# A change to a kernel

A Trainium2 kernel in raw Bass. Each change is traced through the code before it is run; then its result is given, and at the end why.

## The inputs

From the reference program:

~~~python
kernel_name = 'mk_adaln_d2_jaxref_r4_1e0c80'
~~~

The reference program's inputs, by name, type and shape:

~~~text
L0_attn_x: float32 [2, 2048, 256]
L0_attn_Wqkv: float32 [256, 768]
L0_attn_Wproj: float32 [256, 256]
L0_attn_lambda_q1: float32 [128]
L0_attn_lambda_k1: float32 [128]
L0_attn_lambda_q2: float32 [128]
L0_attn_lambda_k2: float32 [128]
L0_ffn_W: float32 [256, 256]
L0_ffn_b: float32 [256]
L0_ffn_V_r: float32 [256, 32]
L0_ffn_C: float32 [256, 32]
L0_c: float32 [2, 256]
L0_wmod: float32 [256, 1536]
L1_attn_w_qkv: float32 [384, 256]
L1_attn_w_out: float32 [256, 128]
L1_attn_b_out: float32 [256]
L1_ffn_attn_mask: bool [1024, 1024]
L1_ffn_Wg: float32 [256, 16]
L1_ffn_Wq: float32 [16, 256, 64]
L1_ffn_bq: float32 [16, 64]
L1_ffn_Wkv: float32 [16, 256, 128]
L1_ffn_bkv: float32 [16, 128]
L1_ffn_Wo: float32 [16, 64, 256]
L1_ffn_bo: float32 [256]
L1_ffn_ln_g: float32 [256]
L1_ffn_ln_b: float32 [256]
L1_c: float32 [2, 256]
L1_wmod: float32 [256, 1536]
~~~

## The kernel

This version passes the check below. Parts that the changes do not touch are left out, as marked.

~~~python
import math
from contextlib import ExitStack
import numpy as np
import concourse.bass as bass
from concourse import mybir
ALU = mybir.AluOpType
ACT = mybir.ActivationFunctionType
AX = mybir.AxisListType
F32 = mybir.dt.float32
BF16 = mybir.dt.bfloat16
P = 128
B, S, D = 2, 2048, 256
HD = 16
KV = 8
QH = 4
GROUPS = B * KV
ROWS = S // KV
C = 512
NJ = S // C
TB = C // P
# ... lines 21 to 27 left out
EPS = 1e-5
LAMBDA_INIT = 0.8 - 0.6 * math.exp(-0.3)
INNER = 128
# ... lines 31 to 55 left out
WPARTS = 6
# ... lines 57 to 112 left out
class Turns:
    def __init__(self, i, turns=1, n=0):
        self.i, self.turns, self.n = i, turns, n
    def __add__(self, k):
        return Turns(self.i, self.turns, self.n + k)
    def __sub__(self, k):
        return self + -k
    def __mul__(self, k):
        return Turns(self.i, self.turns * k, self.n * k)
    __radd__, __rmul__ = __add__, __mul__
def upto(count):
    return count.i * count.turns + count.n if isinstance(count, Turns) else count
LEAD_TURN = {A_LAST[j] + 4: j for j in NEXT}
HEAD_DMAS = QH + 1
BLOCKS = 2 * D // HD
PACK_DMAS = (QH + 2) * sum(len(parts) for parts in PARTS_Q)
# ... lines 129 to 136 stand in the diff
        def ps(name, shape, dt=F32):
            return ctx.enter_context(nc.psum_tensor(name, shape, dt))
        def sem(name):
            return sems.enter_context(nc.semaphore(name))
        identb = sb("identb", [P, P], BF16)
        cmod = sb("cmod", [P, 2, 2, GROUPS])
        pick = sb("pick", [P, 2, P], BF16)
        future = sb("future", [P, 2, P], BF16)
# ... lines 145 to 151 stand in the diff
        probs = sb("probs", [P, P_RING, QH, C])
        xg = sb("xg", [P, 2, D])
        xhat = sb("xhat", [P, 2, D])
        stats = sb("stats", [P, 2, 6])
        mv = sb("mv", [P, 2, 2])
# ... lines 157 to 163 stand in the diff
        m_part = sb("m_part", [P, 2, QH, TB, NJ])
        m_max = sb("m_max", [P, QH, TB])
        m_neg = sb("m_neg", [P, QH, 2, TB], BF16)
        m_minus = sb("m_minus", [P, QH, TB])
        zeros = sb("zeros", [P, QH, TB])
        m_rows = sb("m_rows", [32, P], BF16)
        o_sb = sb("o_sb", [P, C])
        o_rl = sb("o_rl", [P, TB, QH])
        o_w = sb("o_w", [P, TB, QH])
        o_rows = sb("o_rows", [P, C])
        o_sc = sb("o_sc", [P, TB * QH * HD])
        cT = sb("cT", [P, 2, 2, B])
        cE = sb("cE", [P, 8])
        cS = sb("cS", [P, 2, 2, B])
# ... lines 178 to 184 stand in the diff
        a_bank = [ps(f"a_bank{i}", [P, C]) for i in range(A_RING)]
        b_bank = [ps(f"b_bank{i}", [P, C]) for i in range(B_RING)]
        acc = ps("acc", [P, C])
        misc = b_bank[B_RING - 1]
        scratch = [nc.dram_tensor(f"scratch{i}", [ROWS * 3 * D], F32, kind="Internal").ap() for i in range(2)]
# ... lines 190 to 194 left out
        ln_step, m_step, m_negated, o_inverted = sem("ln_step"), sem("m_step"), sem("m_negated"), sem("o_inverted")
        x_loaded, stats_ready, rstd_ready, xhat_ready = sem("x_loaded"), sem("stats_ready"), sem("rstd_ready"), sem("xhat_ready")
        misc_filled = sem("misc_filled")
        hT_ready, rows_ready, rows_out, heads_in, v_in = (sem("hT_ready"), sem("rows_ready"), sem("rows_out"),
# ... lines 199 to 223 left out
        def _(sp):
# ... lines 225 to 248 left out
            def heads_from_dram(n, buf):
                sp.wait_ge(rows_out, 48 * (n + 1))
                if n:
                    sp.wait_ge(parts_ready, n)
# ... lines 253 to 257 left out
                sp.dma_start(headT[HD * QH:HD * (QH + 1), :].rearrange("e (a b r) -> e a b r", a=QH, b=BLOCKS // QH),
                             k.rearrange("(b e a r) -> e a b r", b=BLOCKS // QH, e=HD, a=QH)).then_inc(heads_in, 16)
            def pack(n, buf, steps_done):
                if steps_done is not None:
                    sp.wait_ge(pv_done, upto(START + steps_done))
                    sp.wait_ge(parts_ready, upto(n + 1))
                for p in range(3):
                    if steps_done is None:
                        sp.wait_ge(*((part0_ready, PIECES), (rest_ready, 2 * ROUND_AT), (parts_ready, 1))[p])
                    for n2 in range(2):
                        for r, (pq, pk) in enumerate(zip(PARTS_Q[n2], PARTS_K[n2])):
                            for side in range(2 if pk == p else 0):
                                at = HALF * side + HD * r
                                sp.dma_start(k_pack[buf][at:at + HD, n2, :], part[p][HD * QH:HD * (QH + 1), :]).then_inc(packs_in, 16)
                            for h in range(QH if pq == p else 0):
                                at = HALF * (h % 2) + HD * r
                                sp.dma_start(q_pack[buf][at:at + HD, h // 2, n2, :], part[p][HD * h:HD * (h + 1), :]).then_inc(packs_in, 16)
                sp.dma_start(v_tile[buf][:, :, 0:HD], regions(buf)[2].rearrange("(t p d) -> p t d", p=P, d=HD)).then_inc(v_in[buf], 16)
            def maxima_rows(count, buf, j):
                sp.wait_ge(m_copied, upto(count))
                for h in range(QH):
                    at = HALF * (h % 2) + SMALL
                    sp.dma_start(q_pack[buf][at:at + 2, h // 2, 1, C * j:C * (j + 1)], m_rows[2 * TB * h:2 * TB * (h + 1), :]) \
# ... lines 281 to 284 left out
            sp.wait_ge(pool_consts, POOL_CONSTS)
            pack(0, 0, None)
            heads_from_dram(1, 1)
            maxima_rows(1, 0, 0)
# ... lines 289 to 294 stand in the diff
                    pack(g + 1, 1 - par, STEPS * g)
                maxima_rows(4 * g + 3, par, 2)
                if more:
# ... lines 298 to 300 left out
                if g + 1 < GROUPS:
# ... lines 302 to 304 left out
        def _(pool):
# ... lines 306 to 344 left out
            def inverse_deviation(n):
# ... lines 346 to 348 left out
                pool.tensor_tensor(rstd[:, :], veps[:, :], expo[:, 0:2], ALU.pow).then_inc(rstd_ready, 1)
# ... lines 350 to 363 left out
            def negate(m):
# ... lines 365 to 367 left out
                pool.tensor_tensor(m_neg[:, :, 0, :], zeros[:, :, :], m_max[:, :, :], ALU.subtract).then_inc(m_negated, 1)
                pool.tensor_tensor(m_minus[:, :, :], zeros[:, :, :], m_max[:, :, :], ALU.subtract).then_inc(m_negated, 1)
                pool.wait_ge(m_negated, 2 * m + 2)
                pool.tensor_tensor(m_neg[:, :, 1, :], m_minus[:, :, :], m_neg[:, :, 0, :], ALU.subtract).then_inc(m_ready, 1)
# ... lines 372 to 383 left out
                                   pattern=[[0, QH]] + [[0, blocks]] * (blocks > 1) + [[1, P]],
                                   channel_multiplier=-1).then_inc(b_masked, 2)
            def pair(n):
# ... lines 387 to 393 stand in the diff
                if n:
                    pool.wait_ge(o_added, n)
                pool.tensor_tensor(o_w[:, :, :], o_rl[:, :, :], signs[:, :, :], ALU.mult).then_inc(o_weighed, 1)
                pool.wait_ge(o_weighed, n + 1)
                pool.tensor_tensor(o, o_rows[:, :].rearrange("p (t h e) -> p t h e", t=TB, h=QH)[:, :, :, 0:HD],
                                   o_w[:, :, :].unsqueeze(3).broadcast_to([P, TB, QH, HD]), ALU.mult).then_inc(o_scaled, 1)
                pool.wait_ge(o_scaled, n + 1)
                pool.tensor_tensor(dst, halves[:, :, :, 0, :], halves[:, :, :, 1, :], ALU.add).then_inc(o_added, 1)
            for n in range(TAIL):
# ... lines 403 to 405 left out
                if g + 2 < GROUPS and s == DEVIATION_AT:
# ... lines 407 to 416 left out
        def _(dve):
            dve.wait_ge(act_consts, 1)
            dve.tensor_scalar(cE[:, :], cE[:, :], 1.0, None, ALU.add).then_inc(dve_step, 1)
# ... lines 420 to 422 left out
            dve.tensor_tensor(cS[:, :, :, :].rearrange("p l k b -> p (l k b)"), cT[:, :, :, :].rearrange("p l k b -> p (l k b)"),
                              cE[:, :], ALU.mult).then_inc(dve_step, 1)
# ... lines 425 to 428 left out
            def normalise(n):
                dve.wait_ge(x_loaded, upto(16 * (n + 1)))
                for r in range(2):
                    dve.bn_stats(stats[:, r, :], xg[:, r, :]).then_inc(ln_step, 1)
# ... lines 433 to 438 left out
            def centre(n):
                dve.wait_ge(rstd_ready, upto(n + 1))
                if not (isinstance(n, int) and n == 0):
                    dve.wait_ge(hT_ready, upto(2 * n))
                dve.tensor_scalar(xhat[:, 0, :], xg[:, 0, :], mv[:, 0, 0:1], rstd[:, 0:1], ALU.subtract, ALU.mult)
                dve.tensor_scalar(xhat[:, 1, :], xg[:, 1, :], mv[:, 1, 0:1], rstd[:, 1:2], ALU.subtract, ALU.mult) \
                    .then_inc(xhat_ready, 1)
# ... lines 446 to 554 left out
        def _(act):
# ... lines 556 to 559 left out
            def shift_rows(n, no, misc=misc):
# ... lines 561 to 563 left out
                for k in range(2):
                    ins = act.activation(hT[:, k, :], misc[:, 2 * P * k:2 * P * (k + 1)], ACT.Identity,
                                         bias=cmod[:, 0, k, bass.ds(upto(n), 1)], scale=cmod[:, 1, k, bass.ds(upto(n), 1)])
# ... lines 567 to 635 left out
        def _(pe):
# ... lines 637 to 790 left out
            for n in range(TAIL):
# ... lines 792 to 803 left out
                for use in uses_at(n):
# ... lines 805 to 808 left out
                    if what == "W":
                        project(k // WPARTS, k % WPARTS, bank)
                    if what == "M":
                        turn_maxima(k, bank)
                    if what == "O":
# ... lines 814 to 841 stand in the diff
        fT = sb("fT", [P, B, 2, 2, P])
        st = sb("st", [P, 2, B, 2, 6])
# ... lines 844 to 909 stand in the diff
                        pool.wait_ge(x1_made, upto(2 * n + b + 1))
# ... lines 911 to 942 stand in the diff
                    dve.bn_stats(st[:, which, b, k, :], src(k)).then_inc(ln_step[which][b], 2)
                dve.wait_ge(ln_step[which][b], upto(8 * n + 4))
# ... lines 945 to 951 stand in the diff
                                            ALU.subtract, ALU.mult)
                ins.then_inc(xh_made[which][b], 1)
# ... lines 954 to 959 stand in the diff
                        dve.tensor_tensor(x1[:, b, :, :], bank[b][0][:, :].rearrange("p (k d) -> p k d", k=2), slot(n, b), ALU.add) \
                            .then_inc(x1_made, 1)
                        moments(n, 0, b, lambda k: x1[:, b, k, :], x1_made)
                    for b in range(B):
                        centre(n, 0, b, lambda k: x1[:, b, k, :], f_turned)
                if bb:
                    m = n - 1
                    for b in range(B):
                        dve.wait_ge(f_made, upto(2 * m + b + 1))
                        dve.wait_ge(x1b_made, upto(2 * m + b + 1))
# ... lines 970 to 998 stand in the diff
                        act.wait_ge(f_turned, upto(2 * m + b + 1))
                        for k in range(2):
                            ins = act.activation(fT[:, b, k, :, :].rearrange("p c q -> p (c q)"), bank[b][3][:, D * k:D * (k + 1)],
                                                 ACT.Identity, bias=colmod[:, 2, k, b:b + 1], scale=colmod[:, 3, k, b:b + 1])
                        ins.then_inc(f_taken, 1)
                if c:
                    m = n - 2
                    for b in range(B):
                        act.wait_ge(h_turned, upto(2 * m + b + 1))
                        for k in range(2):
                            ins = act.activation(h1T[:, b, k, :].rearrange("p (c n) -> p n c", n=NB)[:, bass.ds(upto(m), 1), :],
# ... lines 1010 to 1062 stand in the diff
                                ins = pe.transpose(bank[b][3][:, P * (2 * k + cc):P * (2 * k + cc + 1)],
                                                   xh[:, 0, b, cc, P * k:P * (k + 1)], ident[:, :])
# ... lines 1065 to 1080 stand in the diff
                                ins = pe.transpose(bank[b][2][:, P * (2 * k + cc):P * (2 * k + cc + 1)],
                                                   xh[:, 1, b, cc, P * k:P * (k + 1)], ident[:, :])
                        ins.then_inc(h_turned, 1)
# ... lines 1084 to 1097 stand in the diff
        def sb(name, shape, dt=F32):
            return ctx.enter_context(nc.sbuf_tensor(name, shape, dt))
        def sem(name):
            return sems.enter_context(nc.semaphore(name))
        NT = S // P
        PT_RING = 4
        qkT = sb("qkT", [P, B, 2, S])
        p1 = sb("p1", [P, 2, S])
# ... lines 1106 to 1125 left out
        before = [sum(chunks[:u]) for u in range(N + 1)]
# ... lines 1127 to 1133 left out
        def region(u):
            first = 0 if u % 2 == 0 else 5 - chunks[u]
# ... lines 1136 to 1143 left out
        def _(pe):
# ... lines 1145 to 1174 left out
            def turn(n):
                u, g = GROUPS_OF_KEYS[n]
                pe.wait_ge(exped, n + 1)
                wait_for_bank(("keys", n))
                for k in range(width(u, g) // P):
                    at = C * g + P * k
                    ins = pe.transpose(bank_of(("keys", n))[:, P * k:P * (k + 1)], p1[:, u % 2, at:at + P], ident[:, :])
                ins.then_inc(turned, 1)
# ... lines 1183 to 1210 left out
        def _(dve):
# ... lines 1212 to 1229 left out
            def scale(u):
# ... lines 1231 to 1245 left out
        def _(act):
# ... lines 1247 to 1249 left out
            def exponential(u, g):
# ... lines 1251 to 1256 left out
                act.activation(p1[:, u % 2, C * g:C * g + w], region(u)[:, C * g:C * g + w], ACT.Exp, bias=nm[:, u % 2:u % 2 + 1],
                               scale=INNER ** -0.5, accum_out=ls[:, u % 2, g:g + 1]).then_inc(exped, 1)
# ... lines 1259 to 1282 left out
def layer1_out(nc, sems, keep, aoT, out):
    rowmod, x2, woT, last_rows = keep
    with ExitStack() as ctx:
        def sb(name, shape, dt=F32):
            return ctx.enter_context(nc.sbuf_tensor(name, shape, dt))
        def sem(name):
            return sems.enter_context(nc.semaphore(name))
        NB = S // ROWS
# ... lines 1291 to 1299 left out
        mv = sb("mv3", [P, 2, B, 2, 2])
        ve = sb("ve3", [P, 2, B, 2])
        rs = sb("rs3", [P, 2, B, 2])
        half = sb("half3", [P, 2])
        eps = sb("eps3", [P, 2])
        zero = sb("zero", [P, 2])
        minus = sb("minus", [P, 2, B, 2])
        shift = sb("shift", [P, 2, B, 2])
        res = sb("res", [P, B, 2, D])
        bank = [ctx.enter_context(nc.psum_tensor(f"o_bank{b}", [P, C], F32)) for b in range(B)]
        consts, staged, projected, x3_made, x3b_made = (sem("consts3"), sem("staged"), sem("projected"), sem("x3_made"),
                                                        sem("x3b_made"))
        ln_step = [[sem(f"s3_{n}{b}") for b in range(B)] for n in range(2)]
        ve_made = [[sem(f"ve3_{n}{b}") for b in range(B)] for n in range(2)]
        rs_made = [[sem(f"rs3_{n}{b}") for b in range(B)] for n in range(2)]
# ... lines 1315 to 1318 left out
        def run(eng, turn):
            turn(0, True, False, False)
            turn(1, True, True, False)
            turn(2, True, True, True)
            with eng.Fori(3, NB - 1) as n:
                turn(Turns(n), True, True, True)
            turn(NB - 1, True, True, True)
            turn(NB, False, True, True)
            turn(NB + 1, False, False, True)
        def wait_over(eng, s, count):
            if not (isinstance(count, int) and count <= 0):
                eng.wait_ge(s, upto(count))
# ... lines 1331 to 1349 left out
        def _(act):
            def centre(n, which, b, dst, src, done):
                act.wait_ge(rs_made[which][b], upto(n + 1))
                for k in range(2):
                    ins = act.activation(dst[:, b, k, :], src[:, b, k, :], ACT.Identity, bias=shift[:, which, b, k:k + 1],
                                         scale=rs[:, which, b, k:k + 1])
                ins.then_inc(done, 1)
            def stage(n):
                for b in range(B):
                    wait_over(act, projected, 2 * n + b - 1)
                    act.activation(ao[:, b, :].unsqueeze(1), aoT[:, b, bass.ds(upto(n), 1), :], ACT.Copy).then_inc(staged, 1)
            stage(0)
            def turn(n, a, bb, c):
                if a and (not isinstance(n, int) or n + 1 < NB):
                    stage(n + 1)
                if a:
                    for b in range(B):
                        wait_over(act, hs_made, 2 * n + b - 1)
                        centre(n, 0, b, hn, x3, hn_made)
                if bb:
                    for b in range(B):
                        wait_over(act, yg_made[b], n - 1)
                        centre(n - 1, 1, b, yn, h2, yn_made)
            run(act, turn)
        @block.tensor
        def _(pe):
            pe.wait_ge(consts, 4)
            def turn(n, a, bb, c):
                if a:
                    for b in range(B):
                        pe.wait_ge(staged, upto(2 * n + b + 1))
                        wait_over(pe, x3_made, 2 * n + b - 1)
                        for k in range(2):
                            cols = bank[b][:, D * k:D * (k + 1)]
                            pe.matmul(cols, ao[:, b, P * k:P * (k + 1)], woT[:, b, :], start=True, stop=False)
                            ins = pe.matmul(cols, one[0:1, :], last_rows[0:1, 0, b, :], start=False, stop=True)
                        ins.then_inc(projected, 1)
            run(pe, turn)
        @block.gpsimd
        def _(pool):
# ... lines 1390 to 1394 left out
            def deviation(n, which, b):
                pool.wait_ge(ln_step[which][b], upto(8 * n + 8))
                pool.tensor_tensor(ve[:, which, b, :], mv[:, which, b, :, 1], eps[:, :], ALU.add).then_inc(ve_made[which][b], 1)
                pool.tensor_tensor(minus[:, which, b, :], zero[:, :], mv[:, which, b, :, 0], ALU.subtract).then_inc(ve_made[which][b], 1)
                pool.wait_ge(ve_made[which][b], upto(3 * n + 2))
                pool.tensor_tensor(rs[:, which, b, :], ve[:, which, b, :], half[:, :], ALU.pow).then_inc(ve_made[which][b], 1)
                pool.wait_ge(ve_made[which][b], upto(3 * n + 3))
                pool.tensor_tensor(shift[:, which, b, :], minus[:, which, b, :], rs[:, which, b, :], ALU.mult) \
                    .then_inc(rs_made[which][b], 1)
            def turn(n, a, bb, c):
                if a:
                    for b in range(B):
                        deviation(n, 0, b)
                if bb:
                    for b in range(B):
                        deviation(n - 1, 1, b)
                    gain(pool, n - 1, 0)
                if a:
                    for b in range(B):
                        pool.wait_ge(hn_made, upto(2 * n + b + 1))
                        wait_over(pool, h2_made, 2 * n + b - 1)
                        pool.tensor_tensor(hs[:, b, :, :], hn[:, b, :, :], rowmod[:, 4, b, :].unsqueeze(1).broadcast_to([P, 2, D]),
                                           ALU.mult).then_inc(hs_made, 1)
            run(pool, turn)
        @block.vector
        def _(dve):
            def moments(n, which, src, made):
# ... lines 1422 to 1425 left out
                for b in range(B):
                    dve.wait_ge(ln_step[which][b], upto(8 * n + 4))
                    for k in range(2):
                        dve.bn_aggr(mv[:, which, b, k, :], st[:, which, b, k, :]).then_inc(ln_step[which][b], 2)
            def turn(n, a, bb, c):
# ... lines 1431 to 1439 left out
                if c:
                    for b in range(B):
# ... lines 1442 to 1446 left out
                        dve.tensor_tensor(res[:, b, :, :], slot(o, b), yg[:, b, :, :], ALU.add).then_inc(res_made, 1)
                if a:
                    for b in range(B):
                        dve.tensor_tensor(slot(n, b), x3[:, b, :, :], last_rows[:, 2, b, :].unsqueeze(1).broadcast_to([P, 2, D]),
                                          ALU.add).then_inc(x3b_made, 1)
                if bb:
                    for b in range(B):
                        dve.wait_ge(hs_made, upto(2 * m + b + 1))
                        wait_over(dve, yn_made, 2 * m + b - 1)
                        dve.tensor_tensor(h2[:, b, :, :], hs[:, b, :, :], rowmod[:, 3, b, :].unsqueeze(1).broadcast_to([P, 2, D]),
                                          ALU.add).then_inc(h2_made, 1)
                    moments(m, 1, h2, h2_made)
            run(dve, turn)
def adaln_kernel(nc, x, Wqkv, Wproj, lq1, lk1, lq2, lk2, fW, fb, fV, fC, c0, wmod0, w_qkv, w_out, b_out,
                 ln_g, ln_b, c1, wmod1, out):
    with ExitStack() as sems, ExitStack() as ctx:
        def sb(name, shape):
            return ctx.enter_context(nc.sbuf_tensor(name, shape, F32))
        ident = sb("ident", [P, P])
# ... lines 1466 to 1481 stand in the diff
        layer1_out(nc, sems, (rowmod, x2, woT, last_rows), aoT, out)
_INS = ["L0_attn_x", "L0_attn_Wqkv", "L0_attn_Wproj", "L0_attn_lambda_q1", "L0_attn_lambda_k1", "L0_attn_lambda_q2",
        "L0_attn_lambda_k2", "L0_ffn_W", "L0_ffn_b", "L0_ffn_V_r", "L0_ffn_C", "L0_c", "L0_wmod", "L1_attn_w_qkv",
# ... lines 1485 to 1498 left out
~~~

## The check

Each version is built for the chip and then run in the instruction-level simulator with its race detector on. The run must end, and the outputs must be finite and agree with the reference within bounds. A version can fail by a data race, a semaphore race, a deadlock, NaN or inf, wrong values, a read of memory that it has not written, or a refusal by the build. The simulator fills memory that was never written with NaN and refuses most reads of bytes that still belong to an earlier tile. The race detector takes semaphore waits and drains, with what follows from them, as order. Queue order serves between TensorE's matmuls and transposes, except in the row-tile case below; on another engine it does not order a compute instruction's write after an earlier compute instruction's read, whatever the distance. It also counts as data races, when nothing orders them, two engines on one PSUM bank and 32-partition quadrant, reads included; two matmuls from different row tiles of one tiling mode into one bank and quadrant; and two Pool instructions in which different Q7 cores both read or both write the same 16 partitions, the cores being counted from each operand's start partition. A wait on an engine's compute instruction covers its earlier compute instructions. Most reads of SBUF or PSUM bytes last written under another tensor's name are refused, padding included.

## Change 1, to the kernel above

~~~diff
--- before.py
+++ after.py
@@ -129,8 +129,9 @@
 START = 1
 POOL_CONSTS = 25
 ROW_MODS = [(0, 0, (2, 5), 0), (0, 1, (2, 5), 0), (1, 0, (2, 3), 2), (1, 0, (4, 5), 4), (1, 1, (2, 3), 2), (1, 1, (4, 5), 4)]
-def layer0_attention(nc, sems, keep, x, Wqkv, lq1, lk1, lq2, lk2, c0, wmod0, c1, wmod1):
-    ident, mask_a, colmod, rowmod, attn = keep
+def layer0_attention(nc, sems, keep, early, x, Wqkv, lq1, lk1, lq2, lk2, c0, wmod0, c1, wmod1):
+    ident, mask_a, colmod, rowmod, attn, wqkv, qkvT = keep
+    load_weights, w_loaded = early
     with ExitStack() as ctx:
         def sb(name, shape, dt=F32):
             return ctx.enter_context(nc.sbuf_tensor(name, shape, dt))
@@ -145,7 +146,6 @@
         signs = sb("signs", [P, TB, QH])
         starts = sb("starts", [P, 4])
         expo = sb("expo", [P, 8])
-        wqkv = sb("wqkv", [P, 2, 3 * D])
         q_pack = [sb(f"q_pack{i}", [P, QH // 2, 2, S], BF16) for i in range(2)]
         k_pack = [sb(f"k_pack{i}", [P, 2, S], BF16) for i in range(2)]
         v_tile = [sb(f"v_tile{i}", [P, S // P, 32]) for i in range(2)]
@@ -157,7 +157,6 @@
         veps = sb("veps", [P, 2])
         rstd = sb("rstd", [P, 2])
         hT = sb("hT", [P, 2, ROWS])
-        qkvT = sb("qkvT", [P, WPARTS, D])
         headT = sb("headT", [P, S])
         rest = sb("rest", [P, S])
         part = [sb(f"part{i}", [P, S], BF16) for i in range(3)]
@@ -178,7 +177,7 @@
         cSb = sb("cSb", [P, 2, 2, B, P])
         lam_in = sb("lam_in", [P, 4, P])
         lam = sb("lam", [P, 8])
-        wmods = attn[:, :, :, :].rearrange("p g t e -> p (g t e)")[:, 0:6 * D * 4].rearrange(
+        wmods = attn[:, :, :, :].rearrange("p b t e -> p (b t e)")[:, 0:6 * D * 4].rearrange(
             "p (l k n) -> p l k n", l=2, k=2)
         gate_t = (headT, rest)
         products = o_sb[:, 0:2 * P].rearrange("p (l n) -> p l n", l=2)
@@ -289,6 +288,10 @@
             maxima_rows(2, 0, 1)
             for g in range(GROUPS):
                 par, more = g % 2, g + 2 < GROUPS
+                if g == GROUPS - 1:
+                    sp.wait_ge(rows_ready, WPARTS * GROUPS)
+                    sp.wait_ge(rows_out, 48 * GROUPS)
+                    load_weights(sp)
                 if more:
                     load_x(g + 2, g + 2)
                 if g + 1 < GROUPS:
@@ -387,7 +390,7 @@
                 g, j = n // NJ, n % NJ
                 o = o_sc[:, :].rearrange("p (t h e) -> p t h e", t=TB, h=QH)
                 halves = o_sc[:, :].rearrange("p (t a c e) -> p t a c e", t=TB, a=2, c=2)
-                dst = attn[:, g, TB * j:TB * (j + 1), :].rearrange("p t (a e) -> p t a e", a=2)
+                dst = attn[:, g // KV, TB * j:TB * (j + 1), 2 * HD * (g % KV):2 * HD * (g % KV + 1)].rearrange("p t (a e) -> p t a e", a=2)
                 pool.wait_ge(o_inverted, n + 1)
                 if n == 0:
                     pool.wait_ge(lam_step, 7)
@@ -814,28 +817,20 @@
                         turn_output(k, bank)
                 for u in ahead[2:]:
                     score_maxima(u)
-def layer0_out(nc, sems, keep, x, Wproj, fW, fb, fV, fC, w_qkv, w_out, b_out, ln_g, ln_b):
+def layer0_out(nc, sems, keep, weights, w_loaded, x):
     ident, colmod, rowmod, attn, x2, h1T, w1T, woT, last_rows = keep
+    wp, wq_in, wo_in, f_in, rows_in, fv_in, fc_in = weights
     with ExitStack() as ctx:
         def sb(name, shape, dt=F32):
             return ctx.enter_context(nc.sbuf_tensor(name, shape, dt))
         def sem(name):
             return sems.enter_context(nc.semaphore(name))
-        wp = sb("wp", [P, 2, D])
         wp_g = sb("wp_g", [P, B, 2, D])
-        f_in = sb("f_in", [P, 2, D])
-        fv_in = sb("fv_in", [P, 2, 32])
-        fc_in = sb("fc_in", [P, 2, 32])
         fvT = sb("fvT", [32, 2, P])
         fcT = sb("fcT", [32, 2, P])
         w_eff = sb("w_eff", [P, B, 2, D])
-        wq_in = sb("wq_in", [P, 3, D])
-        wo_in = sb("wo_in", [P, 2, P])
-        rows_in = sb("rows_in", [P, 4, D])
         f_bias = sb("f_bias", [P, B, D])
-        o_in = sb("o_in", [P, B, 2, D])
-        aT = sb("aT", [P, B, 2, 2, P])
-        y = sb("y", [P, B, 2, D])
+        mid = sb("mid", [P, B, 2, D])
         x1 = sb("x1", [P, B, 2, D])
         x1b = sb("x1b", [P, B, 2, D])
         xh = sb("xh", [P, 2, B, 2, D])
@@ -844,66 +839,65 @@
         mv = sb("mv2", [P, 2, B, 2, 2])
         ve = sb("ve", [P, 2, B, 2])
         rs = sb("rs", [P, 2, B, 2])
-        half = sb("half", [P, 2])
-        eps = sb("eps", [P, 2])
+        minus = sb("minus2", [P, B, 2])
+        shift = sb("shift2", [P, B, 2])
+        zero = sb("zero2", [P, B, 2])
+        half = sb("half", [P, B, 2])
+        eps = sb("eps", [P, B, 2])
         bank = [[ctx.enter_context(nc.psum_tensor(f"bank{b}{n}", [P, C], F32)) for n in range(4)] for b in range(B)]
-        w_loaded, setup_filled, setup_taken, gated, half_set, x_in = (
-            sem("w_loaded"), sem("setup_filled"), sem("setup_taken"), sem("gated"), sem("half_set"), sem("x_in"))
-        o_copied, a_turned, a_taken, y_made, y_taken, z_made, x1_made, x1b_made = (
-            sem("o_copied"), sem("a_turned"), sem("a_taken"), sem("y_made"), sem("y_taken"), sem("z_made"), sem("x1_made"),
-            sem("x1b_made"))
+        setup_filled, setup_taken, scaled, gated, half_set, x_in = (sem("setup_filled"), sem("setup_taken"), sem("scaled"),
+                                                                    sem("gated"), sem("half_set"), sem("x_in"))
+        mid_made, mid_taken, z_made, x1_made, x1b_made = (sem("mid_made"), sem("mid_taken"), sem("z_made"), sem("x1_made"),
+                                                          sem("x1b_made"))
         f_turned, f_taken, f_made, x2_made, h_turned, h_taken = (sem("f_turned"), sem("f_taken"), sem("f_made"), sem("x2_made"),
                                                                 sem("h_turned"), sem("h_taken"))
         ln_step = [[sem(f"ln_step{n}{b}") for b in range(B)] for n in range(2)]
-        ve_made = [[sem(f"ve_made{n}{b}") for b in range(B)] for n in range(2)]
-        rs_made = [[sem(f"rs_made{n}{b}") for b in range(B)] for n in range(2)]
+        ve_made = [sem(f"ve_made{b}") for b in range(B)]
+        rs_made, shift_step = [sem(f"rs_made{b}") for b in range(B)], sem("shift_step")
         xh_made = [[sem(f"xh_made{n}{b}") for b in range(B)] for n in range(2)]
         NB = S // ROWS
-        GATED = 14
-        def run(eng, turn):
-            turn(0, True, False, False)
-            turn(1, True, True, False)
-            turn(2, True, True, True)
-            with eng.Fori(3, NB - 1) as n:
-                turn(Turns(n), True, True, True)
-            turn(NB - 1, True, True, True)
-            turn(NB, False, True, True)
-            turn(NB + 1, False, False, True)
+        GATED = 6
+        def run(turn):
+            for n in range(NB + 2):
+                turn(n, n < NB, 1 <= n <= NB, n >= 2)
         def wait_over(eng, s, count):
             if not (isinstance(count, int) and count <= 0):
                 eng.wait_ge(s, upto(count))
         block = ctx.enter_context(nc.Block())
         @block.sync
         def _(sp):
-            sp.dma_start(wp[:, :, :], Wproj.rearrange("(k p) n -> p k n", p=P)).then_inc(w_loaded, 16)
-            sp.dma_start(f_in[:, :, :], fW.rearrange("(k p) n -> p k n", p=P)).then_inc(w_loaded, 16)
-            sp.dma_start(fv_in[:, :, :], fV.rearrange("(k p) n -> p k n", p=P)).then_inc(w_loaded, 16)
-            sp.dma_start(fc_in[:, :, :], fC.rearrange("(k p) n -> p k n", p=P)).then_inc(w_loaded, 16)
-            sp.dma_start(wq_in[:, :, :], w_qkv.rearrange("(k p) n -> p k n", p=P)).then_inc(w_loaded, 16)
-            sp.dma_start(wo_in[:, :, :], w_out.rearrange("(k p) n -> p k n", p=P)).then_inc(w_loaded, 16)
-            for k, v in enumerate((fb, b_out, ln_g, ln_b)):
-                sp.dma_start(rows_in[:, k, :], v.rearrange("(o n) -> o n", o=1).broadcast_to([P, D])).then_inc(w_loaded, 16)
-            for b in range(B):
-                for k in range(2):
-                    sp.dma_start(x2[:, :, b, k, :], x[b, P * NB * k:P * NB * (k + 1), :].rearrange("(c n) d -> c n d", n=NB)) \
-                        .then_inc(x_in, 16)
+            for n in range(NB):
+                for b in range(B):
+                    for k in range(2):
+                        sp.dma_start(x2[:, n, b, k, :], x[b, P * NB * k:P * NB * (k + 1), :].rearrange("(c n) d -> c n d", n=NB)[:, n, :]) \
+                            .then_inc(x_in, 16)
         @block.gpsimd
         def _(pool):
-            pool.memset(half[:, :], -0.5).then_inc(half_set, 1)
-            pool.memset(eps[:, :], EPS).then_inc(half_set, 1)
-            pool.wait_ge(half_set, 2)
-            def deviation(n, which, b):
-                pool.wait_ge(ln_step[which][b], upto(8 * n + 8))
-                pool.tensor_tensor(ve[:, which, b, :], mv[:, which, b, :, 1], eps[:, :], ALU.add).then_inc(ve_made[which][b], 1)
-                pool.wait_ge(ve_made[which][b], upto(n + 1))
-                pool.tensor_tensor(rs[:, which, b, :], ve[:, which, b, :], half[:, :], ALU.pow).then_inc(rs_made[which][b], 1)
+            pool.memset(half[:, :, :], -0.5).then_inc(half_set, 1)
+            pool.memset(eps[:, :, :], EPS).then_inc(half_set, 1)
+            pool.memset(zero[:, :, :], 0.0).then_inc(half_set, 1)
+            pool.wait_ge(half_set, 3)
+            def deviation(n, b):
+                pool.wait_ge(ln_step[0][b], 8 * n + 8)
+                pool.tensor_tensor(ve[:, 0, b, :], mv[:, 0, b, :, 1], eps[:, 0, :], ALU.add).then_inc(ve_made[b], 1)
+                pool.wait_ge(ve_made[b], n + 1)
+                pool.tensor_tensor(rs[:, 0, b, :], ve[:, 0, b, :], half[:, 0, :], ALU.pow).then_inc(rs_made[b], 1)
+            def scale_and_shift(n):
+                for b in range(B):
+                    pool.wait_ge(ln_step[1][b], 8 * n + 8)
+                wait_over(pool, xh_made[1][B - 1], n)
+                pool.tensor_tensor(ve[:, 1, :, :], mv[:, 1, :, :, 1], eps[:, :, :], ALU.add).then_inc(shift_step, 1)
+                pool.tensor_tensor(minus[:, :, :], zero[:, :, :], mv[:, 1, :, :, 0], ALU.subtract).then_inc(shift_step, 1)
+                pool.wait_ge(shift_step, 4 * n + 2)
+                pool.tensor_tensor(rs[:, 1, :, :], ve[:, 1, :, :], half[:, :, :], ALU.pow).then_inc(shift_step, 1)
+                pool.wait_ge(shift_step, 4 * n + 3)
+                pool.tensor_tensor(shift[:, :, :], minus[:, :, :], rs[:, 1, :, :], ALU.mult).then_inc(shift_step, 1)
             def turn(n, a, bb, c):
                 if a:
                     for b in range(B):
-                        deviation(n, 0, b)
+                        deviation(n, b)
                 if bb:
-                    for b in range(B):
-                        deviation(n - 1, 1, b)
+                    scale_and_shift(n - 1)
                 if a:
                     pool.wait_ge(gated, GATED)
                     for b in range(B):
@@ -911,32 +905,30 @@
                         wait_over(pool, x2_made, 2 * n + b - 1)
                         pool.tensor_tensor(x1b[:, b, :, :], x1[:, b, :, :], f_bias[:, b, :].unsqueeze(1).broadcast_to([P, 2, D]),
                                            ALU.add).then_inc(x1b_made, 1)
-            run(pool, turn)
+            run(turn)
         @block.vector
         def _(dve):
             def gate(out, in0, in1, op=ALU.mult):
                 dve.tensor_tensor(out, in0, in1, op).then_inc(gated, 1)
             dve.wait_ge(w_loaded, 160)
             for b in range(B):
-                gate(wp_g[:, b, :, :], wp[:, :, :], rowmod[:, 0, b, :].unsqueeze(1).broadcast_to([P, 2, D]))
-                gate(f_bias[:, b, :], rows_in[:, 0, :], rowmod[:, 1, b, :])
-                gate(last_rows[:, 0, b, :], rows_in[:, 1, :], rowmod[:, 2, b, :])
-                gate(last_rows[:, 1, b, :], rows_in[:, 2, :], rowmod[:, 5, b, :])
-                gate(last_rows[:, 2, b, :], rows_in[:, 3, :], rowmod[:, 5, b, :])
+                dve.tensor_tensor(wp_g[:, b, :, :], wp, rowmod[:, 0, b, :].unsqueeze(1).broadcast_to([P, 2, D]), ALU.mult) \
+                    .then_inc(scaled, 1)
             dve.wait_ge(setup_filled, 1)
-            dve.tensor_copy(fvT[:, :, :], bank[0][0][0:32, 0:2 * P].rearrange("p (k n) -> p k n", k=2)).then_inc(setup_taken, 1)
-            dve.tensor_copy(fcT[:, :, :], bank[0][0][0:32, 2 * P:4 * P].rearrange("p (k n) -> p k n", k=2)).then_inc(setup_taken, 1)
+            dve.tensor_copy(fvT[:, :, :], bank[0][2][0:32, 0:2 * P].rearrange("p (k n) -> p k n", k=2)).then_inc(setup_taken, 1)
+            dve.tensor_copy(fcT[:, :, :], bank[0][2][0:32, 2 * P:4 * P].rearrange("p (k n) -> p k n", k=2)).then_inc(setup_taken, 1)
             for k in range(2):
                 dve.wait_ge(setup_filled, 2 + k)
-                dve.tensor_copy(w1T[:, k, :], bank[0][1 + k][:, 0:3 * P]).then_inc(setup_taken, 1)
+                dve.tensor_copy(w1T[:, k, :], bank[k][3][:, 0:3 * P]).then_inc(setup_taken, 1)
             dve.wait_ge(setup_filled, 4)
             for b in range(B):
-                dve.tensor_tensor(woT[:, b, :], bank[0][3][:, 0:D], rowmod[:, 2, b, :], ALU.mult).then_inc(setup_taken, 1)
+                dve.tensor_tensor(woT[:, b, :], bank[1][2][:, 0:D], rowmod[:, 2, b, :], ALU.mult).then_inc(setup_taken, 1)
+            for b in range(B):
+                gate(f_bias[:, b, :], rows_in[:, 0, :], rowmod[:, 1, b, :])
             for k in range(2):
                 dve.wait_ge(setup_filled, 5 + k)
                 for b in range(B):
-                    gate(w_eff[:, b, k, :], bank[1][k][:, 0:D], rowmod[:, 1, b, :])
-            dve.wait_ge(x_in, 64)
+                    gate(w_eff[:, b, k, :], bank[0][2 + k][:, 0:D], rowmod[:, 1, b, :])
             def moments(n, which, b, src, made):
                 dve.wait_ge(made, upto(2 * n + b + 1))
                 for k in range(2):
@@ -945,7 +937,7 @@
                 for k in range(2):
                     dve.bn_aggr(mv[:, which, b, k, :], st[:, which, b, k, :]).then_inc(ln_step[which][b], 2)
             def centre(n, which, b, src, used):
-                dve.wait_ge(rs_made[which][b], upto(n + 1))
+                dve.wait_ge(rs_made[b], n + 1)
                 wait_over(dve, used, 2 * n + b - 1)
                 for k in range(2):
                     ins = dve.tensor_scalar(xh[:, which, b, k, :], src(k), mv[:, which, b, k, 0:1], rs[:, which, b, k:k + 1],
@@ -954,6 +946,7 @@
             def turn(n, a, bb, c):
                 slot = lambda m, b: x2[:, bass.ds(upto(m), 1), b, :, :].rearrange("p m k d -> p (m k) d")
                 if a:
+                    dve.wait_ge(x_in, 64 * (n + 1))
                     for b in range(B):
                         dve.wait_ge(z_made, upto(2 * n + b + 1))
                         wait_over(dve, x1b_made, 2 * n + b - 1)
@@ -970,29 +963,29 @@
                         dve.tensor_tensor(slot(m, b), bank[b][1][:, :].rearrange("p (k d) -> p k d", k=2), x1b[:, b, :, :], ALU.add) \
                             .then_inc(x2_made, 1)
                         moments(m, 1, b, lambda k: x2[:, bass.ds(upto(m), 1), b, k, :].rearrange("p m d -> p (m d)"), x2_made)
-                    for b in range(B):
-                        centre(m, 1, b, lambda k: x2[:, bass.ds(upto(m), 1), b, k, :].rearrange("p m d -> p (m d)"), h_turned)
-            run(dve, turn)
+                if n == 0:
+                    for b in range(B):
+                        gate(last_rows[:, 0, b, :], rows_in[:, 1, :], rowmod[:, 2, b, :])
+                        gate(last_rows[:, 1, b, :], rows_in[:, 2, :], rowmod[:, 5, b, :])
+                        gate(last_rows[:, 2, b, :], rows_in[:, 3, :], rowmod[:, 5, b, :])
+            run(turn)
         @block.scalar
         def _(act):
-            def stage(n):
-                for b in range(B):
-                    for t in range(2):
-                        ins = act.activation(o_in[:, b, t, :].rearrange("p (g e) -> p g e", g=KV).unsqueeze(2),
-                                             attn[:, KV * b:KV * (b + 1), bass.ds(upto(2 * n + t), 1), :], ACT.Copy)
-                    ins.then_inc(o_copied, 1)
-            stage(0)
             def turn(n, a, bb, c):
+                if c:
+                    m = n - 2
+                    act.wait_ge(shift_step, 4 * m + 4)
+                    for b in range(B):
+                        wait_over(act, h_turned, 2 * m + b - 1)
+                        for k in range(2):
+                            ins = act.activation(xh[:, 1, b, k, :], x2[:, m, b, k, :], ACT.Identity, bias=shift[:, b, k:k + 1],
+                                                 scale=rs[:, 1, b, k:k + 1])
+                        ins.then_inc(xh_made[1][b], 1)
                 if a:
                     for b in range(B):
-                        act.wait_ge(a_turned, upto(2 * n + b + 1))
-                        act.activation(aT[:, b, :, :, :].rearrange("p k t q -> p (k t q)"), bank[b][0][:, :], ACT.Copy) \
-                            .then_inc(a_taken, 1)
-                    if not isinstance(n, int) or n + 1 < NB:
-                        stage(n + 1)
-                    for b in range(B):
-                        act.wait_ge(y_made, upto(2 * n + b + 1))
-                        act.activation(y[:, b, :, :].rearrange("p t d -> p (t d)"), bank[b][1][:, :], ACT.Copy).then_inc(y_taken, 1)
+                        act.wait_ge(mid_made, 2 * n + b + 1)
+                        wait_over(act, z_made, 2 * n + b - 1)
+                        act.activation(mid[:, b, :, :].rearrange("p k d -> p (k d)"), bank[b][1][:, :], ACT.Copy).then_inc(mid_taken, 1)
                 if bb:
                     m = n - 1
                     for b in range(B):
@@ -1010,53 +1003,51 @@
                                                  bank[b][2][:, D * k:D * (k + 1)].unsqueeze(1), ACT.Identity,
                                                  bias=colmod[:, 4, k, b:b + 1], scale=colmod[:, 5, k, b:b + 1])
                         ins.then_inc(h_taken, 1)
-            run(act, turn)
+            run(turn)
         @block.tensor
         def _(pe):
             pe.wait_ge(w_loaded, 160)
             for k in range(2):
-                pe.transpose(bank[0][0][0:32, P * k:P * (k + 1)], fv_in[:, k, :], ident[:, :])
+                pe.transpose(bank[0][2][0:32, P * k:P * (k + 1)], fv_in[:, k, :], ident[:, :])
             for k in range(2):
-                ins = pe.transpose(bank[0][0][0:32, P * (2 + k):P * (3 + k)], fc_in[:, k, :], ident[:, :])
+                ins = pe.transpose(bank[0][2][0:32, P * (2 + k):P * (3 + k)], fc_in[:, k, :], ident[:, :])
             ins.then_inc(setup_filled, 1)
             for k in range(2):
                 for e in range(3):
-                    ins = pe.transpose(bank[0][1 + k][:, P * e:P * (e + 1)], wq_in[:, e, P * k:P * (k + 1)], ident[:, :])
+                    ins = pe.transpose(bank[k][3][:, P * e:P * (e + 1)], wq_in[:, e, P * k:P * (k + 1)], ident[:, :])
                 ins.then_inc(setup_filled, 1)
             for o in range(2):
-                ins = pe.transpose(bank[0][3][:, P * o:P * (o + 1)], wo_in[:, o, :], ident[:, :])
+                ins = pe.transpose(bank[1][2][:, P * o:P * (o + 1)], wo_in[:, o, :], ident[:, :])
             ins.then_inc(setup_filled, 1)
-            pe.wait_ge(setup_taken, 2)
-            for k in range(2):
-                for o in range(2):
-                    cols = bank[1][k][:, P * o:P * (o + 1)]
-                    pe.matmul(cols, f_in[:, o, P * k:P * (k + 1)], ident[:, :], start=True, stop=False)
-                    ins = pe.matmul(cols, fvT[:, k, :], fcT[:, o, :], start=False, stop=True)
-                ins.then_inc(setup_filled, 1)
-            pe.wait_ge(gated, GATED)
-            pe.wait_ge(setup_taken, 6)
+            def joint_weights():
+                for k in range(2):
+                    pe.wait_ge(setup_taken, 2 + k)
+                    for o in range(2):
+                        cols = bank[0][2 + k][:, P * o:P * (o + 1)]
+                        pe.matmul(cols, f_in[:, o, P * k:P * (k + 1)], ident[:, :], start=True, stop=False)
+                        ins = pe.matmul(cols, fvT[:, k, :], fcT[:, o, :], start=False, stop=True)
+                    ins.then_inc(setup_filled, 1)
+            def middle(n):
+                for b in range(B):
+                    wait_over(pe, x2_made, 2 * n + b - 3)
+                    for k in range(2):
+                        for t in range(2):
+                            ins = pe.matmul(bank[b][1][:, D * k:D * (k + 1)], attn[:, b, 2 * n + t, P * k:P * (k + 1)],
+                                            wp_g[:, b, t, :], start=t == 0, stop=t == 1)
+                    ins.then_inc(mid_made, 1)
             def turn(n, a, bb, c):
                 if a:
-                    for b in range(B):
-                        pe.wait_ge(o_copied, upto(2 * n + b + 1))
-                        wait_over(pe, x1_made, 2 * n + b - 1)
-                        for k in range(2):
-                            for t in range(2):
-                                ins = pe.transpose(bank[b][0][:, P * (2 * k + t):P * (2 * k + t + 1)],
-                                                   o_in[:, b, t, P * k:P * (k + 1)], ident[:, :])
-                        ins.then_inc(a_turned, 1)
-                    for b in range(B):
-                        pe.wait_ge(a_taken, upto(2 * n + b + 1))
-                        wait_over(pe, x2_made, 2 * n + b - 3)
-                        for t in range(2):
-                            for k in range(2):
-                                ins = pe.matmul(bank[b][1][:, D * t:D * (t + 1)], aT[:, b, k, t, :], wp[:, k, :],
-                                                start=k == 0, stop=k == 1)
-                        ins.then_inc(y_made, 1)
+                    if n == 0:
+                        pe.wait_ge(scaled, 2)
+                    middle(n)
+                if n == 0:
+                    joint_weights()
+                if n == 1:
+                    pe.wait_ge(gated, GATED)
                 if bb:
                     m = n - 1
                     for b in range(B):
-                        pe.wait_ge(xh_made[0][b], upto(m + 1))
+                        pe.wait_ge(xh_made[0][b], m + 1)
                         wait_over(pe, f_taken, 2 * m + b - 1)
                         for k in range(2):
                             for cc in range(2):
@@ -1065,16 +1056,17 @@
                         ins.then_inc(f_turned, 1)
                 if a:
                     for b in range(B):
-                        pe.wait_ge(y_taken, upto(2 * n + b + 1))
+                        pe.wait_ge(mid_taken, 2 * n + b + 1)
+                        wait_over(pe, x1_made, 2 * n + b - 1)
                         for cc in range(2):
-                            for t in range(2):
-                                ins = pe.matmul(bank[b][0][:, D * cc:D * (cc + 1)], y[:, b, t, P * cc:P * (cc + 1)],
-                                                wp_g[:, b, t, :], start=t == 0, stop=t == 1)
+                            for k in range(2):
+                                ins = pe.matmul(bank[b][0][:, D * cc:D * (cc + 1)], wp[:, k, P * cc:P * (cc + 1)], mid[:, b, k, :],
+                                                start=k == 0, stop=k == 1)
                         ins.then_inc(z_made, 1)
                 if c:
                     m = n - 2
                     for b in range(B):
-                        pe.wait_ge(xh_made[1][b], upto(m + 1))
+                        pe.wait_ge(xh_made[1][b], m + 1)
                         wait_over(pe, h_taken, 2 * m + b - 1)
                         for k in range(2):
                             for cc in range(2):
@@ -1084,14 +1076,14 @@
                 if bb:
                     m = n - 1
                     for b in range(B):
-                        pe.wait_ge(f_taken, upto(2 * m + b + 1))
+                        pe.wait_ge(f_taken, 2 * m + b + 1)
                         wait_over(pe, x2_made, 2 * m + b - 1)
                         for cc in range(2):
                             for k in range(2):
                                 ins = pe.matmul(bank[b][1][:, D * cc:D * (cc + 1)], fT[:, b, k, cc, :], w_eff[:, b, k, :],
                                                 start=k == 0, stop=k == 1)
                         ins.then_inc(f_made, 1)
-            run(pe, turn)
+            run(turn)
 def layer1_attention(nc, sems, keep, aoT, v1):
     ident, h1T, w1T, tri = keep
     with ExitStack() as ctx:
@@ -1466,16 +1458,30 @@
         mask_a = sb("mask_a", [P, C])
         colmod = sb("colmod", [P, 6, 2, B])
         rowmod = sb("rowmod", [P, 6, B, D])
-        attn = sb("attn", [P, GROUPS, S // P, 2 * HD])
-        layer0_attention(nc, sems, (ident, mask_a, colmod, rowmod, attn), x, Wqkv, lq1, lk1, lq2, lk2, c0, wmod0, c1, wmod1)
+        attn = sb("attn", [P, B, S // P, D])
+        wqkv = sb("wqkv", [P, 2, 3 * D])
+        qkvT = sb("qkvT", [P, WPARTS, D])
+        low = sb("low", [P, 4, 32])
+        w_loaded = sems.enter_context(nc.semaphore("w_loaded"))
+        first, second = wqkv[:, :, :].rearrange("p k n -> p (k n)"), qkvT[:, :, :].rearrange("p w n -> p (w n)")
+        weights = (first[:, 0:2 * D].rearrange("p (k n) -> p k n", k=2), first[:, 2 * D:5 * D].rearrange("p (k n) -> p k n", k=3),
+                   first[:, 5 * D:6 * D].rearrange("p (k n) -> p k n", k=2), second[:, 0:2 * D].rearrange("p (k n) -> p k n", k=2),
+                   second[:, 2 * D:6 * D].rearrange("p (k n) -> p k n", k=4), low[:, 0:2, :], low[:, 2:4, :])
+        def load_weights(sp):
+            wp, wq_in, wo_in, f_in, rows_in, fv_in, fc_in = weights
+            for tile, w in ((wp, Wproj), (f_in, fW), (fv_in, fV), (fc_in, fC), (wq_in, w_qkv), (wo_in, w_out)):
+                sp.dma_start(tile, w.rearrange("(k p) n -> p k n", p=P)).then_inc(w_loaded, 16)
+            for k, v in enumerate((fb, b_out, ln_g, ln_b)):
+                sp.dma_start(rows_in[:, k, :], v.rearrange("(o n) -> o n", o=1).broadcast_to([P, D])).then_inc(w_loaded, 16)
+        layer0_attention(nc, sems, (ident, mask_a, colmod, rowmod, attn, wqkv, qkvT), (load_weights, w_loaded), x, Wqkv, lq1, lk1,
+                         lq2, lk2, c0, wmod0, c1, wmod1)
         x2 = sb("x2", [P, KV, B, 2, D])
         h1T = sb("h1T", [P, B, 2, S])
         w1T = sb("w1T", [P, 2, 3 * INNER])
         woT = sb("woT", [P, B, D])
         last_rows = sb("last_rows", [P, 3, B, D])
-        layer0_out(nc, sems, (ident, colmod, rowmod, attn, x2, h1T, w1T, woT, last_rows), x, Wproj, fW, fb, fV, fC, w_qkv,
-                   w_out, b_out, ln_g, ln_b)
-        free = attn[:, :, :, :].rearrange("p g t e -> p (g t e)")
+        layer0_out(nc, sems, (ident, colmod, rowmod, attn, x2, h1T, w1T, woT, last_rows), weights, w_loaded, x)
+        free = attn[:, :, :, :].rearrange("p b t e -> p (b t e)")
         aoT = free[:, 0:B * S].rearrange("p (b n c) -> p b n c", b=B, n=KV)
         v1 = free[:, B * S:2 * B * S].rearrange("p (b t d) -> p b t d", b=B, t=S // P)
         layer1_attention(nc, sems, (ident, h1T, w1T, mask_a[:, C - P:C]), aoT, v1)
~~~

### Trace

1. Hunks in order.
- Signature: `keep` gains `wqkv, qkvT`; `early` carries `load_weights, w_loaded`.
- `wqkv`, `qkvT` move to the outer scope.
- `wmods` is a rename over `attn`.
- SP, group 15: two waits, then ten weight DMAs into `wqkv`, `qkvT`, `low`.
- `dst` in `pair`: new `attn` layout `[P, B, 16, D]`.
- `layer0_out`: `mid` replaces `o_in`, `aT`, `y`; setup moves to banks 2 and 3; `GATED` is 6; the loop is unrolled.
- SP: 32 x DMAs on `x_in`, four per n.
- Pool: `scale_and_shift` with `shift_step`; ScalarE makes `xh[:, 1]`.
- VectorE: per-turn `x_in` wait, late `last_rows`.
- TensorE: `middle`, `joint_weights`, reordered product.
- `adaln_kernel`: weight views, `low`, `attn`.

2. Are weights loaded over live bytes? SP at g = 15 waits `rows_ready` 6*16 = 96 and `rows_out` 48*16 = 768. The latter covers every row DMA out of `qkvT`. The line that increments `rows_ready` is left out; by its name and count it marks all six parts of all groups, after each projection has read `wqkv`. The loads are ten DMAs, 160, and both readers wait `w_loaded` 160, the whole total. Writes and reads both go through the names `wqkv`, `qkvT` and `low`. `heads_from_dram(n)` waits `rows_out` 48*(n+1), so the last rows do not visibly depend on a later SP line.

3. Does the layout still match? For g = 9, `dst` is `attn[:, 1, t, 32:64]`, shape [128, 4, 32], split into 2 by 16. Formerly group 9 was gathered into columns 32..63 for b = 1. They agree.

4. Is the new product the same? Before, y = A Wp, then z = y^T Wg. Now mid = A^T Wg, accumulated over t at columns D*k, and z sums over k `wp[:, k, P*cc:...]` transposed times `mid[:, b, k, :]`, which is Wp^T A^T Wg. The two are equal. Each accumulation closes before the next `start` in its bank, so cleared bits lose nothing.

5. Setup banks. `setup_taken` goes 1, 2 (fvT, fcT from bank[0][2]), 3 (bank[0][3]), 4 (bank[1][3]), 5, 6 (bank[1][2]). `joint_weights` writes bank[0][2] after 2 and bank[0][3] after 3. VectorE reads these after `setup_filled` 5 and 6. `middle(0)` precedes this on TensorE and needs `scaled` 2, VectorE's first work, so nothing circles. `gated` reaches 6 with two `f_bias` and four `w_eff`; TensorE waits for it at n = 1 before bank 3 is reused. The later six increments to 12 come from the same engine afterwards.

6. Banks 0 and 1 in the loop. At n = 2, b = 0, `middle` waits `x2_made` 1, the read of f(0). f(1) into the same bank follows z(2), which waited `mid_taken` 5. At n = 8 there is no mid. `mid` is rewritten after `z_made` 2n+b-1, the previous use for that b; bank 0 after the matching `x1_made`. All closed.

7. Second normalisation. `shift_step` rises by four a turn: waits 4n+2, 4n+3, and ScalarE's 4m+4. Rewriting `rs[:, 1]` and `shift` waits `xh_made[1][1]` n, which covers b = 0 as the earlier instruction. Does VectorE overwrite `mv[:, 1]` while Pool reads it? moments(m, 1) follows `x1b_made` 2m+b+1; Pool makes x1b(m) after `scale_and_shift(m-1)`, so those reads are covered. `xh[:, 1]` is rewritten after `h_turned` 2m+b-1. `minus2`, `zero2`, `half`, `eps` have matching [P, 2, 2] shapes, and Pool waits `half_set` 3.

8. Deadlock at a middle turn, n = 4. ScalarE starts with `shift_step` 12, made in Pool turn 3 from VectorE turn 3, which needs f_made(2) of TensorE turn 3; that needs f_taken(2) of ScalarE turn 3. Each dependency points back. At n = 9 only c runs, on values made in turn 8. No cycle.

9. The x loads. SP runs `for n in range(NB)` with four DMAs each, `.then_inc(x_in, 16)`, with no wait between any of the 32. VectorE waits `dve.wait_ge(x_in, 64 * (n + 1))`: 64, 128, ... 512. Before, four DMAs made exactly 64 and the wait was for the whole total, so no other increment could take part. Now, at the n = 0 wait, up to 512 may be on the way. Can 64 be reached without slot 0 having landed?

10. The Trainium skill, "DMA: Bandwidth & Descriptors", says completion is not FIFO per issuing engine, and that when DMAs in flight share a semaphore, early engine increments of a later one can fill the count of an earlier one. So increments of `x2[:, 1, ...]` can meet the wait of 64 while part of `x2[:, 0, 1, 1, :]` is outstanding. Does something else order turn 0's read of `slot(0, b)`? `z_made` comes from attention and weights only; it says nothing about x. Nothing on SP holds the n = 1 DMAs until the n = 0 wait has passed. The same holds for 128 to 448; only 512 at n = 7 is the full total.

11. Do printed neighbours share one semaphore among free-running DMAs with partial waits? `heads_from_dram` holds on `parts_ready`, and `v_in[buf]` is split by buffer. `w_loaded` is waited at its whole total. None of these justifies the `x_in` wait.

12. Space. `low` adds 1,024 bytes in the first attention; about 12.5 KiB stays live in layer 1, whose other tensors are partly left out, so no sum can be formed. Operands are legal: ScalarE's bias and scale are [P, 1] columns in SBUF, and Pool touches no PSUM.

13. Weighing: the bank, product and normalisation orders close. The open place is `x_in`, where a partial wait can be met by increments of different, unordered DMAs. It sits at the first VectorE turn of `layer0_out` and exists in the program whatever the timing. The matching data race on `x2` follows from the same wait, but the wait itself is the fault. The forecast is a semaphore race on `x_in`.

Verdict before the run: it fails with a semaphore race (chance of passing: 19 in 100).

### Result

The version failed with a semaphore race.

~~~text
SemaphoreRace: DVE (I-33459) waits for semaphore $154 x_in >= 64, which can be met by SP (I-33208) (incremented it to 16), SP (I-33209) (incremented it to 32), SP (I-33210) (incremented it to 48), SP (I-33211) (incremented it to 64) and also by SP (I-33233) (incremented it to 416), SP (I-33234) (incremented it to 432), SP (I-33235) (incremented it to 448), SP (I-33236) (incremented it to 464): on hardware the wait may pass after either.
~~~

## Trying a fix

Steps 9 and 10 found it: `x_in` >= 64, meant for SP I-33208 to I-33211, can also be filled by SP I-33233 to I-33236, counted 416 to 464. Each later group of four DMAs must be issued only after the earlier groups have fully landed.

~~~diff
--- before.py
+++ after.py
@@ -868,4 +868,6 @@
         def _(sp):
             for n in range(NB):
+                if n:
+                    sp.wait_ge(x_in, 64 * n)
                 for b in range(B):
                     for k in range(2):
~~~

At each SP wait the increments issued so far total exactly 64 * n, so nothing can substitute. Later increments then follow those that VectorE's wait counted. SP waits only on its own DMAs, so no cycle arises, and no semaphore or space is added. The remaining risk is a second fault hidden in the reordered `layer0_out` or in the early weight loads; the printed waits there appear to close. Chance of passing: 80 in 100.

The patched version passed the check.

The run confirms that `sp.wait_ge(x_in, 64 * n)` closes the race; the patched version was not run on a chip. The fault is cured, with more order than needed: no x load of one n can overlap those of another. "must be issued only after the earlier groups have fully landed" is too strict, since one semaphore per n would also make each wait a whole total.

## Why change 1 failed

The deciding rule comes from the message and from the Trainium skill's page "DMA: Bandwidth & Descriptors": completion is not FIFO per issuing engine, and a later DMA's early increments can fill an earlier count. Before the change, VectorE waited for the whole total, with no further increment on the way. By that page a chip could add `x1` from a slot not fully landed (not run).

The trace in hindsight. The trace's forecast was right, by the real cause; steps 9 and 10 decided it. Recounted: 8 × 4 × 16 = 512. One figure is false: step 12 gives `low` 1,024 bytes, but `[P, 4, 32]` in F32 is 4 × 32 × 4 = 512 bytes per partition, which is also what its total of 12.5 KiB needs (6,144 + 6,144 + 512 = 12,800); the forecast does not rest on it. Step 2 rested on the left-out increment of `rows_ready`; the patched version, which only adds SP's wait on `x_in`, settles that doubt for this check, as it does the space left unsummed in step 12. The `x2` data race named in step 13 follows from the same wait, and the patch removes it.

To carry over. When one batch of DMAs awaited at its full total becomes a stream awaited in portions, check that each portion has its own semaphore, or that later DMAs are held until the earlier portions have fully landed.
